# A change to a kernel

A Trainium2 kernel in raw Bass. Each change is traced through the code before it is run; then its result is given, and at the end why.

## The inputs

The reference program's inputs, by name, type and shape:

~~~text
x: float32 [4, 512, 512]
ctx_1024: float32 [4, 512, 256]
g_xattn: float32 [2]
g_ffn: float32 [2]
L0_xattn_in_proj_w: float32 [512, 256]
L0_xattn_conv_w: float32 [512, 4]
L0_xattn_conv_b: float32 [512]
L0_xattn_x_proj_w: float32 [48, 512]
L0_xattn_dt_proj_w: float32 [512, 16]
L0_xattn_dt_proj_b: float32 [512]
L0_xattn_A_log: float32 [512, 16]
L0_xattn_D: float32 [512]
L0_ffn_gate_weight: float32 [16, 512]
L0_ffn_expert_bias: float32 [16]
L0_ffn_gate_proj: float32 [16, 256, 512]
L0_ffn_up_proj: float32 [16, 256, 512]
L0_ffn_down_proj: float32 [16, 512, 256]
L0_ffn_shared_gate: float32 [256, 512]
L0_ffn_shared_up: float32 [256, 512]
L0_ffn_shared_down: float32 [512, 256]
L1_xattn_in_proj_w: float32 [512, 256]
L1_xattn_conv_w: float32 [512, 1, 4]
L1_xattn_conv_b: float32 [512]
L1_xattn_x_proj_w: float32 [48, 512]
L1_xattn_dt_proj_w: float32 [512, 16]
L1_xattn_dt_proj_b: float32 [512]
L1_xattn_A_log: float32 [512, 16]
L1_xattn_D: float32 [512]
L1_ffn_base_w: float32 [512, 512]
L1_ffn_base_b: float32 [512]
L1_ffn_router_w: float32 [8, 512]
L1_ffn_router_b: float32 [8]
L1_ffn_lora_A: float32 [8, 512, 16]
L1_ffn_lora_B: float32 [8, 16, 512]
~~~

## The kernel

This version passes the check below. Parts that the changes do not touch are left out, as marked.

~~~python
from contextlib import ExitStack
import concourse.bass as bass
from concourse import mybir
F32 = mybir.dt.float32
I32 = mybir.dt.int32
U32 = mybir.dt.uint32
ALU = mybir.AluOpType
ACT = mybir.ActivationFunctionType
AX = mybir.AxisListType
P = 128
NB, L, D = 4, 512, 512
DM, NS, DR, DC = 256, 16, 16, 4
ET, QT, KC = D // P, L // P, DM // P
NT = NB * QT
NE, TOPK, NGRP, GKEEP, SCALING = 16, 4, 4, 2, 2.5
GSZ = NE // NGRP
INNER = 256
# ... lines 18 to 24 stand in the diff
EPS = 1e-5
CHC = DC + 3 + NS
C_CB, C_DB, C_D, C_A = DC, DC + 1, DC + 2, DC + 3
STAGES = 2 * NB
HS = 2 * NS
BODY = 4
# ... lines 31 to 37 stand in the diff
    with ExitStack() as ctx:
        def sb(name, shape, dt=F32):
            return ctx.enter_context(nc.sbuf_tensor(name, shape, dt))
        def sem(name):
            return ctx.enter_context(nc.semaphore(name))
        X = sb("x_res", [P, NT, D])
        Y = sb("y_scan", [P, NB, ET, L])
        DEL = sb("delta", [P, 2, ET, L])
        DU = sb("du", [P, 2, ET, L])
        DA = sb("decay", [P, 2, 2, L])
        W = sb("state", [P, 4, 2, L])
        BC = sb("bc_rows", [P, 4, 2, L])
        SW = sb("softplus_tmp", [P, ET, L])
        ZS = sb("z_gate", [P, QT, D])
        YSB = sb("expert_out", [P, RT, D])
        HB = sb("hidden", [P, 2, 2 * TILE])
        MW = sb("expert_w", [P, 2, WPK])
        CTX = sb("ctx_t", [P, KC, L])
        INW = sb("in_w", [P, KC, D])
        XPW = sb("xproj_w", [P, 2, ET, DR + 2 * NS])
        DTW = sb("dt_w", [DR + 2 * NS, D])
        CH = sb("chan", [P, 2, ET, CHC])
        AN = sb("neg_a", [P, 2, ET, NS])
        XDBL = sb("x_dbl", [DR + 2 * NS, L])
        ID = sb("ident", [P, P])
        US = sb("upper", [P, P])
        ON = sb("ones", [P, P])
# ... lines 65 to 67 left out
        TG = sb("tanh_gates", [P, 4])
# ... lines 69 to 71 left out
        RS = sb("rstd", [P, QT])
        NBI = sb("neg_mean_rstd", [P, QT])
        SC = sb("scores", [P, QT, NE])
        RK = sb("rank", [P, NT, NE])
        CW = sb("route_w", [P, NT, NE])
        SEL = sb("selected", [P, NT, NE])
# ... lines 78 to 84 stand in the diff
        XN, XNT = Y[:, 2], Y[:, 3]
        XS = ZS[:, 0:RT]
        XST = flat(ZS[:, RT:QT]).rearrange("p (k r) -> p k r", k=ET)
        HT = HB[:, :, :].rearrange("p s (i r) -> p s i r", i=IT)
        T1, T2 = flat(ZS[:, 0:2]), flat(ZS[:, 2:4])
        GK = [W[:, 0:2].rearrange("p a b n -> p (a b) n"), W[:, 2:4].rearrange("p a b n -> p (a b) n"),
              DA[:, :, :, :].rearrange("p a b n -> p (a b) n"),
              MW[:, 1, 0:QT * D].rearrange("p (q n) -> p q n", q=QT)]
# ... lines 93 to 99 stand in the diff
        XN1, XNT1 = [DEL[:, 0], DEL[:, 1]], [DU[:, 0], DU[:, 1]]
        MID, MIDT = BC[:, 0, 0:1].rearrange("p a (q n) -> p (a q) n", q=QT), BC[:, 1, 0]
        PS = ctx.enter_context(nc.psum_tensor("banks", [P, 8, 512], F32))
        PRE = [PS[:, 4], PS[:, 5]]
        AUX = [PS[:, 6], PS[:, 7]]
# ... lines 105 to 111 stand in the diff
        xn_t = xn_d.rearrange("(b q p) n -> b p q n", p=P, q=QT)
# ... lines 113 to 116 left out
        ld_inw, ld_dtw, ld_ffn1 = sem("ld_inw"), sem("ld_dtw"), sem("ld_ffn1")
        ctx_in, bc_stored = sem("ctx_in"), sem("bc_stored")
        bc_in = [sem(f"bc_in{u}") for u in range(BODY)]
        xn_stored, zero_filled = sem("xn_stored"), sem("zero_filled")
        staged = [sem(f"staged{i}") for i in range(2)]
        scattered = [sem(f"scattered{i}") for i in range(2)]
        tw_in = [sem(f"tw_in{i}") for i in range(2)]
        xs_in, ys_stored, out_stored = sem("xs_in"), sem("ys_stored"), sem("out_stored")
        gathered = [sem(f"gathered{q}") for q in range(QT)]
        masks, zeroed, a_ready, tg_ready, counts = sem("masks"), sem("zeroed"), sem("a_ready"), sem("tg_ready"), sem("counts")
# ... lines 127 to 133 stand in the diff
        var_ready, std_step, std_ready, zn_ready, zs_ready = sem("var_ready"), sem("std_step"), sem("std_ready"), sem("zn_ready"), sem("zs_ready")
        yg_done, yt_done, xacc = sem("yg_done"), sem("yt_done"), sem("xacc")
        xn_ready, xnt_done, xnt_ready = sem("xn_ready"), sem("xnt_done"), sem("xnt_ready")
        router_done, sc_ready, ranked = sem("router_done"), sem("sc_ready"), sem("ranked")
        counted, counts_read, slots_ready = sem("counted"), sem("counts_read"), sem("slots_ready")
        shgu_done, shsil_ready, shh_ready, shdown_done, shacc = (
            sem("shgu_done"), sem("shsil_ready"), sem("shh_ready"), sem("shdown_done"), sem("shacc"))
        xt_done, xst_ready, gu_done, sil_ready, h_ready = (
            sem("xt_done"), sem("xst_ready"), sem("gu_done"), sem("sil_ready"), sem("h_ready"))
        hg_ready, y_done, yev, dve_step = sem("hg_ready"), sem("y_done"), sem("yev"), sem("dve_step")
# ... lines 144 to 149 stand in the diff
            return s % 2 if s < NB else s - NB
        def shared_banks(b, it):
            return PRE if b == NB - 1 and it == 0 else AUX
# ... lines 153 to 160 left out
        def _(sp):
# ... lines 162 to 175 left out
            def load_bc(s, i, u):
# ... lines 177 to 179 left out
                sp.dma_start(BC[:, u, :, :], src.rearrange("a c l -> (a c) l").partition_broadcast(P)
                             ).then_inc(bc_in[u], 16)
            def scan_loads(s, turn):
                for u in range(BODY):
                    load_bc(s, turn, u)
            def zero_fill(c):
                sp.dma_start(xs_rows[:, bass.ds(c * per, per), :],
                             YSB[:, 0:1, :].to_broadcast([P, per, D])).then_inc(zero_filled, 16)
            def load_tile_w(j, slot):
                sp.wait_ge(y_done, j * 2 + (PRE_Y - 2))
                e = sp.value_load(TE[0:1, bass.ds(j, 1)] if not isinstance(j, int) else TE[0:1, j:j + 1],
                                  min_val=0, max_val=NE - 1)
                sp.dma_start(MW[:, slot, :], t["moe_w"][bass.ds(e, 1), :, :].rearrange("a p n -> p (a n)")
                             ).then_inc(tw_in[slot], 16)
            def load_tile_x(j):
                sp.wait_ge(xt_done, j)
                src = xs_t[bass.ds(j, 1)] if not isinstance(j, int) else xs_t[j:j + 1]
# ... lines 197 to 206 stand in the diff
            load_layer_dt(0)
            for layer in range(2):
                sp.dma_start(CH[:, layer], t[f"chan{layer}"].rearrange("(e p) n -> p e n", p=P)).then_inc(ld_chan, 16)
# ... lines 210 to 220 left out
            for s in range(FIRST_B):
# ... lines 222 to 228 left out
                if s < NB:
# ... lines 230 to 240 stand in the diff
            sp.wait_ge(xnt_done, QT * NB)
# ... lines 242 to 251 left out
            for i in range(2):
                sp.wait_ge(scattered[i], 16 * 2 * QT * TOPK)
            load_tile_x(0)
# ... lines 255 to 269 stand in the diff
                    load_bc(s, 0, u)
                with sp.Fori(0, TURNS - 1) as i:
                    tile_turn(s, i, False)
# ... lines 273 to 285 stand in the diff
            sp.wait_ge(out_stored, 16 * NB)
        @block.gpsimd
        def _(pool):
# ... lines 289 to 321 left out
            for s in range(FIRST_B):
# ... lines 323 to 326 left out
                for c in range(HPT):
# ... lines 328 to 330 left out
                    if c == 5:
# ... lines 332 to 338 stand in the diff
                    for k in range(TOPK):
# ... lines 340 to 342 left out
            for s in range(FIRST_B, STAGES):
# ... lines 344 to 346 left out
                for c in range(HPT):
                    mul_c(s, TURNS - 1, c)
                    if s + 1 < STAGES:
                        if c == 3:
                            step_round(s + 1)
                        if c == 4:
# ... lines 353 to 358 stand in the diff
                b, q = g // QT, g % QT
                if b:
                    pool.wait_ge(combined, TOPK * QT * (b - 1) + (TOPK - 1) * QT + q + 1)
                for k in range(TOPK):
# ... lines 363 to 368 stand in the diff
                sl = s % 2
                if s >= 2:
# ... lines 371 to 377 stand in the diff
                nc.scalar.activation(flat(DU[:, s % 2]), flat(DU[:, s % 2]), ACT.Silu).then_inc(u_ready, 1)
# ... lines 379 to 386 left out
            def step_abs(s, pair):
                if 2 <= s < NB + 2:
                    act.wait_ge(yt_done, QT * (s - 1))
                elif s == NB + 2:
                    act.wait_ge(scattered[0], 16 * 2 * QT * TOPK)
                elif s == NB + 3:
                    act.wait_ge(shgu_done, IT * NB)
# ... lines 394 to 401 stand in the diff
            def step_log(s):
                act.wait_ge(corr_ready, s + 1)
                nc.scalar.activation(flat(DEL[:, s % 2]), flat(DEL[:, s % 2]), ACT.Ln, bias=1.0).then_inc(ln_ready, 1)
# ... lines 405 to 411 left out
            def z_gate(f):
                act.wait_ge(zn_ready, 2 * f + 1)
                b = f % NB
                for q in range(QT):
                    ins = nc.scalar.activation(ZS[:, q, :], X[:, b * QT + q, :], ACT.Silu, bias=NBI[:, q:q + 1],
                                               scale=RS[:, q:q + 1])
                ins.then_inc(zs_ready, 1)
            def norm(f, xn):
                act.wait_ge(zn_ready, 2 * f + 2)
                if 0 < f < NB:
                    act.wait_ge(xn_stored, 16 * f)
                for q in range(QT):
                    nc.scalar.activation(xn[:, q, :], X[:, (f % NB) * QT + q, :], ACT.Identity, bias=NBI[:, q:q + 1],
                                         scale=RS[:, q:q + 1]).then_inc(xn_ready, 1)
# ... lines 426 to 442 left out
            def norm_t(f, xnt, ks):
                for k in ks:
                    act.wait_ge(xnt_done, ET * f + k + 1)
                    if 0 < f < NB:
                        act.wait_ge(shgu_done, IT * f)
                    nc.scalar.activation(xnt[:, k, :], AUX[k % 2], ACT.Copy).then_inc(xnt_ready, 1)
# ... lines 449 to 457 left out
            def tile_rows(j):
                act.wait_ge(xt_done, j + 1)
                if not isinstance(j, int) or j:
                    act.wait_ge(gu_done, j * 2)
                nc.scalar.activation(flat(XST), flat(XT), ACT.Copy).then_inc(xst_ready, 1)
            def tile_tanh(j, u, it):
                act.wait_ge(gu_done, j * 2 + it + 1)
                act.wait_ge(y_done, j * 2 + (PRE_Y - 2))
                nc.scalar.activation(HT[:, u % 2, it, :], PS[:, it, 0:TILE], ACT.Tanh, scale=0.5).then_inc(sil_ready, 1)
            def tile_out(j):
                act.wait_ge(ys_stored, j * 16 + PRE_YS)
                for r in range(RT):
                    act.wait_ge(y_done, j * 2 + (r + 1 + PRE_Y))
                    nc.scalar.activation(YSB[:, r, :], PS[:, 2 + r], ACT.Copy).then_inc(yev, 1)
# ... lines 472 to 493 left out
            for s in range(FIRST_B):
                f, p, g = s - 1, s + 1, s - 2
                act.wait_ge(delta_ready, s + 1)
                for c in range(HPT):
                    decay(s, 0, c)
                    if c == 1:
# ... lines 500 to 505 stand in the diff
                if s < NB:
                    with act.Fori(1, TURNS - 1) as i:
                        for c in range(HPT):
                            decay(s, i, c)
                turn = TURNS - 1 if s < NB else 1
# ... lines 511 to 528 stand in the diff
                        if s < NB:
# ... lines 530 to 532 left out
                            rstd_exp(2 * s)
# ... lines 534 to 541 stand in the diff
                for c in range(HPT):
                    decay(NB, i, c)
            act.wait_ge(w_free, HS * FIRST_B + PRE_W)
            nc.scalar.activation(flat(Y[:, 0]), flat(PS[:, 0:4]), ACT.Copy).then_inc(y4_ready, 1)
            tile_rows(0)
            def tile_turn(s, i, prep):
                for u in range(BODY):
# ... lines 549 to 560 stand in the diff
                        conv_silu(s + 1)
                    if prep == 2 and u < 2:
# ... lines 563 to 567 left out
                    if prep == 2 and u == 3:
                        seed(s + 1)
# ... lines 570 to 580 stand in the diff
                    rstd(2 * f)
# ... lines 582 to 596 left out
        def _(pe):
            def in_proj(s, pair):
                pe.wait_ge(ctx_in, 16 * (s + 1))
                pe.wait_ge(ld_inw, 16 * (lay(s) + 1))
# ... lines 601 to 610 stand in the diff
                pe.wait_ge(u_ready, s + 1)
                pe.wait_ge(ld_proj, 32)
                for et in range(ET):
                    mm = nc.tensor.matmul(PRE[0][0:DR + 2 * NS, :], XPW[:, lay(s), et, :], DU[:, s % 2, et, :],
                                          start=(et == 0), stop=(et == ET - 1))
                mm.then_inc(xproj_done, 1)
            def dt_proj(s, pair):
# ... lines 618 to 626 stand in the diff
                for et in range(ET):
                    nc.tensor.matmul(PS[:, et], ID[:, :], Y[:, yslot(s), et, :], start=True, stop=True)
            def sum_state(s, i, c):
                pe.wait_ge(mulc_done, i * HPT + (HS * s + c + 1 + PRE_MULC))
                for m in range(2):
                    mm = nc.tensor.matmul(PS[:, 2 * (c % 2) + m], ID[:, :], W[:, c % 4, m, :],
                                          start=False, stop=True, skip_group_check=True)
                mm.then_inc(w_free, 1)
            def y_transposes(f, y, lts):
                pe.wait_ge(yg_done, f + 1)
                for lt in lts:
                    if lt >= 2:
                        pe.wait_ge(xacc, QT * f + lt - 1)
                    for et in range(ET):
                        mm = nc.tensor.transpose(AUX[lt % 2][:, et * P:(et + 1) * P], y[:, et, lt * P:(lt + 1) * P], ID[:, :])
                    mm.then_inc(yt_done, 1)
            def norm_transposes(f, xn, ks):
                pe.wait_ge(xn_ready, QT * (f + 1))
                for k in ks:
                    if k >= 2:
                        pe.wait_ge(xnt_ready, ET * f + k - 1)
                    for q in range(QT):
                        mm = nc.tensor.transpose(AUX[k % 2][:, q * P:(q + 1) * P], xn[:, q, k * P:(k + 1) * P], ID[:, :])
                    mm.then_inc(xnt_done, 1)
# ... lines 651 to 657 left out
            def shared_in(b, it):
                pe.wait_ge(ld_shared, 16)
                if b == NB - 1 and it == 0:
                    pe.wait_ge(dt_read, ET * (NB + 2))
                elif b == NB - 1:
                    pe.wait_ge(counts_read, 1)
                elif it:
                    pe.wait_ge(shh_ready, IT * b + it)
                else:
                    pe.wait_ge(sc_ready, b + 1)
                for g in range(2):
                    for k in range(ET):
                        at = g * WGU + k * INNER + it * P
                        mm = nc.tensor.matmul(shared_banks(b, it)[g], MW[:, 0, at:at + P], XNT[:, k, :], start=(k == 0), stop=(k == ET - 1))
                mm.then_inc(shgu_done, 1)
# ... lines 673 to 680 left out
            def tile_transposes(j):
                pe.wait_ge(xs_in, j * 16 + 16)
                if not isinstance(j, int) or j:
                    pe.wait_ge(xst_ready, j)
                for k in range(ET):
                    for r in range(RT):
                        mm = nc.tensor.transpose(XT[:, k, r * P:(r + 1) * P], XS[:, r, k * P:(k + 1) * P], ID[:, :])
                mm.then_inc(xt_done, 1)
            def tile_in(j, u, half):
                pe.wait_ge(tw_in[u % 2], half * 16 + 16)
                pe.wait_ge(xst_ready, j + 1)
                for it in range(IT):
                    pe.wait_ge(h_ready, j * 2 + (it - 1 + PRE_H))
                    for g in range(2):
                        for k in range(ET):
                            at = g * WGU + k * INNER + it * P
                            mm = nc.tensor.matmul(PS[:, it, g * TILE:(g + 1) * TILE], MW[:, u % 2, at:at + P], XST[:, k, :],
# ... lines 698 to 711 stand in the diff
            for pair in range(2):
                in_proj(0, pair)
# ... lines 714 to 717 left out
            for s in range(FIRST_B):
                f, p, g = s - 1, s + 1, s - 2
# ... lines 720 to 734 stand in the diff
                        pe.wait_ge(xacc, QT * (f + 1))
# ... lines 736 to 741 left out
                turn = TURNS - 1 if s < NB else 1
# ... lines 743 to 760 stand in the diff
                        in_proj(p + 1, 0)
# ... lines 762 to 771 left out
            pe.wait_ge(shacc, QT * NB)
            tile_transposes(0)
            pe.wait_ge(y4_ready, 1)
# ... lines 775 to 782 stand in the diff
                    if prep == 1 and u == 3:
                        x_proj(s + 1)
                    if prep == 2 and u < 2:
# ... lines 786 to 813 stand in the diff
                        for k in range(ET):
# ... lines 815 to 826 stand in the diff
            def link(ins):
                steps[0] += 1
                ins.then_inc(dve_step, 1)
                dve.wait_ge(dve_step, steps[0])
            def conv(s, pair):
                sl = s % 2
                for m, j in enumerate(range(DC - 2, -1, -1)):
                    for h in range(2):
                        et, sh = 2 * pair + h, DC - 1 - j
                        if m == 0:
                            dve.wait_ge(tap_first, ET * s + et + 1)
# ... lines 838 to 844 stand in the diff
                dve.wait_ge(e_ready, 1)
                nc.vector.tensor_scalar(sw, dl, 1.0, -1.0, ALU.add, ALU.add).then_inc(w1_ready, 1)
# ... lines 847 to 870 left out
            def scan_add(f, lts, gate):
                for lt in lts:
                    dve.wait_ge(yt_done, QT * f + lt + 1)
                    xr = X[:, (f % NB) * QT + lt, :]
                    nc.vector.scalar_tensor_tensor(out=xr, in0=AUX[lt % 2], scalar=TG[:, gate:gate + 1], in1=xr, op0=ALU.mult,
                                                   op1=ALU.add).then_inc(xacc, 1)
# ... lines 877 to 890 left out
            def route(b):
# ... lines 892 to 929 left out
                nc.vector.tensor_tensor(cw, cw, tot.unsqueeze(2).to_broadcast([P, QT, NE]), ALU.mult).then_inc(ranked, 1)
            def slots():
                n2 = NT * NE
# ... lines 933 to 940 stand in the diff
                dve.wait_ge(counted, 1)
# ... lines 942 to 963 left out
                for k in range(TOPK):
                    link(nc.vector.tensor_scalar(is_k, RK[:, :, :], float(k), None, ALU.is_equal))
                    link(nc.vector.tensor_tensor(part, is_k, slot, ALU.mult))
                    link(nc.vector.reduce_sum(slk[:, k, :], part, AX.X))
# ... lines 968 to 977 stand in the diff
                u, h = c // 2, c % 2
                if h == 0:
                    dve.wait_ge(bc_in[u], i * 16 + 16 * (NS // BODY * s + 1))
                dve.wait_ge(w_free, i * (2 * BODY) + (HS * s + c + PRE_W - 3))
                nc.vector.tensor_tensor(W[:, c % 4], DU[:, s % 2, 2 * h:2 * h + 2, :], bcast2(BC[:, u, 0, :]),
                                        ALU.mult).then_inc(mulb_done, 1)
# ... lines 984 to 1001 left out
            def tile_hidden(j, u, it):
                h = HT[:, u % 2, it, :]
                dve.wait_ge(sil_ready, j * 2 + it + 1)
                nc.vector.scalar_tensor_tensor(out=h, in0=h, scalar=1.0, in1=PS[:, it, 0:TILE], op0=ALU.add,
                                               op1=ALU.mult).then_inc(hg_ready, 1)
                dve.wait_ge(hg_ready, j * 2 + it + 1)
                nc.vector.tensor_tensor(h, h, PS[:, it, TILE:2 * TILE], ALU.mult).then_inc(h_ready, 1)
# ... lines 1009 to 1014 left out
            def shared_add(b, qs):
                for q in qs:
                    dve.wait_ge(shdown_done, QT * b + q + 1)
                    xr = X[:, b * QT + q, :]
                    nc.vector.scalar_tensor_tensor(out=xr, in0=shared_out_bank(b, q), scalar=TG[:, 2:3], in1=xr, op0=ALU.mult,
                                                   op1=ALU.add).then_inc(shacc, 1)
# ... lines 1021 to 1032 left out
            for s in range(FIRST_B):
                f, p, g = s - 1, s + 1, s - 2
                dve.wait_ge(du_ready, s + 1)
                mul_b(s, 0, 0)
# ... lines 1037 to 1058 stand in the diff
                        conv(p, 1)
                if g >= 0:
                    shared_add(g, (2, 3))
                if s < NB:
                    with dve.Fori(1, TURNS - 1) as i:
                        mul_b(s, i, 0)
# ... lines 1065 to 1073 stand in the diff
                        dve.wait_ge(ld_x[s], 16)
# ... lines 1075 to 1096 left out
            def tile_turn(s, i, prep):
                mul_b(s, i, 0)
                for u in range(BODY):
# ... lines 1100 to 1106 stand in the diff
                        if h and c >= 2:
# ... lines 1108 to 1114 left out
            for s in range(FIRST_B, STAGES):
# ... lines 1116 to 1131 stand in the diff
                        nc.vector.scalar_tensor_tensor(out=xr, in0=GK[q][:, k, :], scalar=CWK[:, k, g:g + 1], in1=xr,
                                                       op0=ALU.mult, op1=ALU.add).then_inc(combined, 1)
# ... lines 1134 to 1143 left out
            def lora_gates(b):
# ... lines 1145 to 1159 left out
                nc.vector.tensor_tensor(
# ... lines 1161 to 1166 stand in the diff
                    nc.vector.scalar_tensor_tensor(out=xr, in0=PS[:, q], scalar=TG[:, 3:4], in1=xr, op0=ALU.mult,
                                                   op1=ALU.add).then_inc(x_final, 1)
            for b in range(NB + 1):
# ... lines 1170 to 1178 left out
                if l >= 0:
# ... lines 1180 to 1192 stand in the diff
    c = np.ascontiguousarray
    out = {"x": c(f["x"]), "ctxT": c(f["ctx_1024"].reshape(NB * L, DM).T),
# ... lines 1195 to 1205 left out
        rows = [w.transpose(0, 2, 1).reshape(n, ET, P, INNER).transpose(0, 2, 1, 3).reshape(n, P, WGU) for w in (gate, up)]
        rows.append(down.transpose(0, 2, 1).reshape(n, IT, P, D).transpose(0, 2, 1, 3).reshape(n, P, IT * D))
        return np.concatenate(rows, axis=2)
# ... lines 1209 to 1232 left out
~~~

## The check

Each version is built for the chip and then run in the instruction-level simulator with its race detector on. The run must end, and the outputs must be finite and agree with the reference within bounds. A version can fail by a data race, a semaphore race, a deadlock, NaN or inf, wrong values, a read of memory that it has not written, or a refusal by the build. The simulator fills memory that was never written with NaN and refuses most reads of bytes that still belong to an earlier tile.

## Change 1, to the kernel above

~~~diff
--- before.py
+++ after.py
@@ -18,7 +18,7 @@
 IT = INNER // P
 TILE = 256
 RT = TILE // P
-NTILE = NB * L * TOPK // TILE + NE
+NTILE = (NB * L * TOPK + NE * (TILE - 1)) // TILE
 WGU = ET * INNER
 WPK = 2 * WGU + IT * D
 E1, RANK1, LSCALE = 8, 16, 2.0
@@ -31,7 +31,7 @@
 TURNS = NS // BODY
 HPT = 2 * BODY
 FIRST_B = NB + 1
-TPS = NTILE // (STAGES - FIRST_B)
+TPS = -(-NTILE // (STAGES - FIRST_B))
 BIG = 3.0e38
 PRE_SCAN, PRE_MULC, PRE_W, PRE_H, PRE_Y, PRE_YEV, PRE_YS = 4, 8, 4, 2, 4, 2, 16
 def build(nc, t):
@@ -78,7 +78,7 @@
         SM = sb("small", [P, 8, QT * NE])
         SLU = sb("slots", [P, TOPK, NT], U32)
         CWK = sb("slot_w", [P, TOPK, NT])
-        TE = sb("tile_expert", [P, NTILE + 1], I32)
+        TE = sb("tile_expert", [P, NTILE], I32)
         def flat(ap):
             return ap.rearrange("p a b -> p (a b)")
         ST = SM[:, 7, 0:QT * 6].rearrange("p (q s) -> p q s", s=6)
@@ -93,7 +93,7 @@
         BW = MW[:, 0, 0:ET * D].rearrange("p (k n) -> p k n", k=ET)
         LA = MW[:, 0, ET * D:ET * D + ET * P].rearrange("p (k n) -> p k n", k=ET)
         LB = MW[:, 0, ET * D + ET * P:ET * D + ET * P + D]
-        BB = SW[0:1, 0, :]
+        BB = SW[:, 0, :]
         DAS = [DA[:, 0], DA[:, 1]] + [
             MW[:, 1, a * 2 * L:(a + 1) * 2 * L].rearrange("p (m n) -> p m n", m=2) for a in range(2)]
         STAGED = [XN, MW[:, 1, 0:QT * D].rearrange("p (q n) -> p q n", q=QT)]
@@ -105,7 +105,7 @@
         XT = flat(PS[:, 6:8]).rearrange("p (k r) -> p k r", k=ET)
         bc_d = nc.dram_tensor("bc_d", (STAGES, 2 * NS, L), F32, kind="Internal").ap()
         xn_d = nc.dram_tensor("xn_d", (NB * L, D), F32, kind="Internal").ap()
-        xs_d = nc.dram_tensor("xs_d", ((NTILE + 1) * TILE, D), F32, kind="Internal").ap()
+        xs_d = nc.dram_tensor("xs_d", ((NTILE) * TILE, D), F32, kind="Internal").ap()
         ys_d = nc.dram_tensor("ys_d", (NTILE * TILE, D), F32, kind="Internal").ap()
         xs_t = xs_d.rearrange("(j r p) n -> j p r n", p=P, r=RT)
         ys_t = ys_d.rearrange("(j r p) n -> j p r n", p=P, r=RT)
@@ -127,7 +127,7 @@
         inproj_done, tap_first, conv_step, u_ready = sem("inproj_done"), sem("tap_first"), sem("conv_step"), sem("u_ready")
         xproj_done, xdbl_ready, dt_done, dt_read = sem("xproj_done"), sem("xdbl_ready"), sem("dt_done"), sem("dt_read")
         e_ready, w1_ready, corr_ready, ln_ready = sem("e_ready"), sem("w1_ready"), sem("corr_ready"), sem("ln_ready")
-        relu_added = sem("relu_added")
+        relu_added, bias_ready, bias_added = sem("relu_added"), sem("bias_ready"), sem("bias_added")
         delta_ready, seed_ready, du_ready = sem("delta_ready"), sem("seed_ready"), sem("du_ready")
         da_ready, mulb_done, scan_done = sem("da_ready"), sem("mulb_done"), sem("scan_done")
         mulc_done, w_free, seeded, y4_ready = sem("mulc_done"), sem("w_free"), sem("seeded"), sem("y4_ready")
@@ -144,6 +144,8 @@
         combined, logit_done, exp_ready, shift_ready = sem("combined"), sem("logit_done"), sem("exp_ready"), sem("shift_ready")
         mid_done, midg_ready, midt_done, midt_ready, ffn_done, x_final = (
             sem("mid_done"), sem("midg_ready"), sem("midt_done"), sem("midt_ready"), sem("ffn_done"), sem("x_final"))
+        def pre_bank(s, et):
+            return PS[:, et] if s == 0 else PRE[et % 2]
         def lay(s):
             return s // NB
         def yslot(s):
@@ -197,10 +199,10 @@
                 sp.dma_start(XS, src.rearrange("a p r n -> p (a r) n")).then_inc(xs_in, 16)
             def store_tile(j):
                 sp.wait_ge(yev, j * 2 + (2 + PRE_YEV))
-                dst = ys_t[bass.ds(j, 1)]
+                dst = ys_t[bass.ds(j, 1)] if not isinstance(j, int) else ys_t[j:j + 1]
                 sp.dma_start(dst.rearrange("a p r n -> p (a r) n"), YSB[:, :, :]).then_inc(ys_stored, 16)
-            rows = (NTILE + 1) * TILE // P
-            per = rows // 14
+            rows = (NTILE) * TILE // P
+            per = rows // (4 * NB)
             xs_rows = xs_d.rearrange("(c p) n -> p c n", p=P)
             load_layer_in(0)
             load_ctx(0)
@@ -230,11 +232,11 @@
                     zero_fill(4 * s)
                 with sp.Fori(1, TURNS - 1) as i:
                     scan_loads(s, i)
-                    if s < NB - 1:
+                    if s < NB:
                         zero_fill(i + 4 * s)
                 if s < NB:
                     scan_loads(s, TURNS - 1)
-                    zero_fill(4 * s + (3 if s < NB - 1 else 1))
+                    zero_fill(4 * s + 3)
                 if s:
                     sp.wait_ge(xn_ready, QT * s)
                     sp.dma_start(xn_t[s - 1], XN).then_inc(xn_stored, 16)
@@ -255,15 +257,17 @@
             def tile_turn(s, i, last):
                 for u in range(BODY):
                     j = i * BODY + (TPS * (s - FIRST_B) + u)
-                    load_tile_x(j + 1)
-                    load_tile_w(j + 1, (u + 1) % 2)
+                    if not isinstance(j, int) or j < NTILE - 1:
+                        load_tile_x(j + 1)
+                        load_tile_w(j + 1, (u + 1) % 2)
                     if u:
                         store_tile(j - 1)
                     if u == 0:
                         load_bc(s, i, BODY - 1)
                     elif not last:
                         load_bc(s, i + 1, u - 1)
-                store_tile(i * BODY + (TPS * (s - FIRST_B) + BODY - 1))
+                if not isinstance(j, int) or j < NTILE:
+                    store_tile(j)
             for s in range(FIRST_B, STAGES):
                 sp.wait_ge(bc_stored, 16 * (s + 1))
                 for u in range(BODY - 1):
@@ -273,13 +277,14 @@
                 if s + 2 < STAGES:
                     load_ctx(s + 2)
                 tile_turn(s, TURNS - 1, True)
+            sp.wait_ge(y_done, 2 * NTILE + PRE_Y)
             for i in range(2):
-                sp.wait_ge(tw_in[i], 16 * (NTILE // 2 + 1 - i))
+                sp.wait_ge(tw_in[i], 16 * ((NTILE - i) // 2))
             sp.dma_start(BW, t["base_wT"].rearrange("(k p) n -> p k n", p=P)).then_inc(ld_ffn1, 16)
             sp.dma_start(LA, t["loraA"].rearrange("(k p) n -> p k n", p=P)).then_inc(ld_ffn1, 16)
             sp.dma_start(LB, t["loraB"]).then_inc(ld_ffn1, 16)
             sp.wait_ge(du_ready, STAGES)
-            sp.dma_start(BB, t["base_b"]).then_inc(ld_ffn1, 16)
+            sp.dma_start(BB, t["base_b"][0, :].partition_broadcast(P)).then_inc(ld_ffn1, 16)
             for b in range(NB):
                 sp.wait_ge(x_final, QT * (b + 1))
                 sp.dma_start(out_t[b], X[:, b * QT:(b + 1) * QT, :]).then_inc(out_stored, 16)
@@ -332,7 +337,7 @@
                         step_relu(s + 1)
                         step_sum(s + 1)
             pool.wait_ge(slots_ready, 2)
-            pool.wait_ge(zero_filled, 16 * 14)
+            pool.wait_ge(zero_filled, 16 * 4 * NB)
             for b in range(NB):
                 pool.wait_ge(staged[b % 2], 16 * (b // 2 + 1))
                 for q in range(QT):
@@ -353,6 +358,11 @@
                             step_relu(s + 1)
                         if c == 5:
                             step_sum(s + 1)
+            def add_bias(b):
+                pool.wait_ge(bias_ready, 1)
+                pool.wait_ge(xn_ready, QT * (NB + b + 1))
+                xr = X[:, b * QT:(b + 1) * QT, :]
+                nc.gpsimd.tensor_tensor(xr, xr, BB.unsqueeze(1).to_broadcast([P, QT, D]), ALU.add).then_inc(bias_added, 1)
             pool.wait_ge(w_free, HS * STAGES + PRE_W)
             pool.wait_ge(ys_stored, 16 * NTILE + PRE_YS)
             for g in range(NT):
@@ -363,6 +373,9 @@
                     nc.gpsimd.indirect_dma_start(
                         out=GK[q][:, k, :], out_offset=None, in_=ys_d,
                         in_offset=bass.IndirectOffsetOnAxis(ap=SLU[:, k, g:g + 1], axis=0)).then_inc(gathered[q], 16)
+                if q == QT - 1 and b:
+                    add_bias(b - 1)
+            add_bias(NB - 1)
         @block.scalar
         def _(act):
             def conv_tap(s, pair):
@@ -371,7 +384,7 @@
                     act.wait_ge(scan_done, HS * (s - 1) + PRE_SCAN)
                 for et in (2 * pair, 2 * pair + 1):
                     act.wait_ge(inproj_done, ET * s + et + 1)
-                    nc.scalar.activation(DU[:, sl, et, :], PRE[et % 2], ACT.Identity, bias=CH[:, lay(s), et, C_CB:C_CB + 1],
+                    nc.scalar.activation(DU[:, sl, et, :], pre_bank(s, et), ACT.Identity, bias=CH[:, lay(s), et, C_CB:C_CB + 1],
                                          scale=CH[:, lay(s), et, DC - 1:DC]).then_inc(tap_first, 1)
             def conv_silu(s):
                 act.wait_ge(conv_step, 3 * ET * (s + 1))
@@ -394,8 +407,8 @@
                 for et in (2 * pair, 2 * pair + 1):
                     act.wait_ge(dt_done, ET * s + et + 1)
                     bias = CH[:, lay(s), et, C_DB:C_DB + 1]
-                    nc.scalar.activation(DEL[:, s % 2, et, :], PRE[et % 2], ACT.Abs, bias=bias)
-                    nc.scalar.activation(Y[:, yslot(s), et, :], PRE[et % 2], ACT.Relu, bias=bias).then_inc(dt_read, 1)
+                    nc.scalar.activation(DEL[:, s % 2, et, :], pre_bank(s, et), ACT.Abs, bias=bias)
+                    nc.scalar.activation(Y[:, yslot(s), et, :], pre_bank(s, et), ACT.Relu, bias=bias).then_inc(dt_read, 1)
             def step_exp(s):
                 act.wait_ge(dt_read, ET * (s + 1))
                 nc.scalar.activation(flat(DEL[:, s % 2]), flat(DEL[:, s % 2]), ACT.Exp, scale=-1.0).then_inc(e_ready, 1)
@@ -500,6 +513,8 @@
                         conv_tap(p, 0)
                         if g >= 0:
                             shared_tanh(g, 1)
+                    if c == 3 and f >= 0:
+                        z_gate(f)
                     if c == 6:
                         conv_tap(p, 1)
                 conv_silu(p)
@@ -511,18 +526,19 @@
                 x_dbl(p)
                 if f >= 0:
                     rstd(2 * f + 1)
-                    norm(f, XN)
                 for c in range(HPT):
                     decay(s, turn, c)
+                    if c == 1 and f >= 0:
+                        norm(f, XN)
                     if c == 2:
                         step_abs(p, 0)
-                        if f >= 0:
-                            norm_t(f, XNT, (0, 1))
                     if c == 3:
                         step_abs(p, 1)
                         step_exp(p)
                         if f >= 0:
-                            norm_t(f, XNT, (2, 3))
+                            norm_t(f, XNT, (0, 1))
+                    if c == 4 and f >= 0:
+                        norm_t(f, XNT, (2, 3))
                     if c == 5:
                         if f >= 0:
                             route_exp(f)
@@ -534,8 +550,6 @@
                     if c == 6 and 0 <= f < NB - 1:
                         shared_tanh(f, 0)
                 seed(p)
-                if s < NB:
-                    z_gate(s)
             for it in range(IT):
                 shared_tanh(NB - 1, it)
             with act.Fori(2, TURNS) as i:
@@ -549,12 +563,18 @@
                     j = i * BODY + (TPS * (s - FIRST_B) + u)
                     if prep == 2 and u == 0:
                         x_dbl(s + 1)
+                    more = not isinstance(j, int) or j < NTILE - 1
+                    here = more or j < NTILE
                     decay(s, i, 2 * u)
-                    tile_tanh(j, u, 0)
+                    if here:
+                        tile_tanh(j, u, 0)
                     decay(s, i, 2 * u + 1)
-                    tile_tanh(j, u, 1)
-                    tile_rows(j + 1)
-                    tile_out(j)
+                    if here:
+                        tile_tanh(j, u, 1)
+                    if more:
+                        tile_rows(j + 1)
+                    if here:
+                        tile_out(j)
                     if prep == 1 and u < 2:
                         conv_tap(s + 1, u)
                     if prep == 1 and u == 3:
@@ -570,11 +590,13 @@
             for s in range(FIRST_B, STAGES):
                 act.wait_ge(delta_ready, s + 1)
                 prep = s + 1 < STAGES
-                with act.Fori(0, TURNS - 2 if prep else TURNS) as i:
+                with act.Fori(0, TURNS - 2 if prep else TURNS - 1) as i:
                     tile_turn(s, i, 0)
                 if prep:
                     tile_turn(s, TURNS - 2, 1)
-                    tile_turn(s, TURNS - 1, 2)
+                tile_turn(s, TURNS - 1, 2 if prep else 0)
+            act.wait_ge(ld_ffn1, 16 * 4)
+            nc.scalar.activation(BB, BB, ACT.Copy, scale=TG[:, 3:4]).then_inc(bias_ready, 1)
             for b in range(NB + 1):
                 f, l = NB + b, b - 1
                 if b < NB:
@@ -601,10 +623,10 @@
                 if s:
                     pe.wait_ge(dt_read, ET * s)
                 for et in (2 * pair, 2 * pair + 1):
-                    if pair:
+                    if pair and s:
                         pe.wait_ge(conv_step, 3 * ET * s + 4 + et - 1)
                     for k in range(KC):
-                        mm = nc.tensor.matmul(PRE[et % 2], INW[:, k, et * P:(et + 1) * P], CTX[:, k, :],
+                        mm = nc.tensor.matmul(pre_bank(s, et), INW[:, k, et * P:(et + 1) * P], CTX[:, k, :],
                                               start=(k == 0), stop=(k == KC - 1))
                     mm.then_inc(inproj_done, 1)
             def x_proj(s):
@@ -618,9 +640,9 @@
                 pe.wait_ge(xdbl_ready, s + 1)
                 pe.wait_ge(ld_dtw, 16 * (lay(s) + 1))
                 for et in (2 * pair, 2 * pair + 1):
-                    if pair:
+                    if pair and s:
                         pe.wait_ge(dt_read, ET * s + et - 1)
-                    nc.tensor.matmul(PRE[et % 2], DTW[2 * NS:, et * P:(et + 1) * P], XDBL[2 * NS:, :],
+                    nc.tensor.matmul(pre_bank(s, et), DTW[2 * NS:, et * P:(et + 1) * P], XDBL[2 * NS:, :],
                                      start=True, stop=True).then_inc(dt_done, 1)
             def sum_skip(s):
                 pe.wait_ge(seed_ready, s + 1)
@@ -698,14 +720,16 @@
                                                   start=(k == 0), stop=(k == ET - 1))
                     mm.then_inc(gu_done, 1)
             def tile_out(j, u):
-                pe.wait_ge(h_ready, j * 2 + (2 + PRE_H))
-                for r in range(RT):
-                    pe.wait_ge(yev, j * 2 + (r - 1 + PRE_YEV))
-                    for it in range(IT):
+                for it in range(IT):
+                    pe.wait_ge(h_ready, j * 2 + (it + 1 + PRE_H))
+                    for r in range(RT):
+                        if it == 0:
+                            pe.wait_ge(yev, j * 2 + (r - 1 + PRE_YEV))
                         at = 2 * WGU + it * D
                         mm = nc.tensor.matmul(PS[:, 2 + r], HT[:, u % 2, it, r * P:(r + 1) * P], MW[:, u % 2, at:at + D],
                                               start=(it == 0), stop=(it == IT - 1))
-                    mm.then_inc(y_done, 1)
+                        if it == IT - 1:
+                            mm.then_inc(y_done, 1)
             pe.sem_inc(w_free, PRE_W)
             pe.sem_inc(y_done, PRE_Y)
             pe.wait_ge(masks, 6)
@@ -720,15 +744,16 @@
                 if g >= 0:
                     shared_out(g, (0, 1))
                 if f >= 0:
-                    if g >= 0:
-                        pe.wait_ge(shacc, QT * g + 2)
-                    y_transposes(f, Y[:, yslot(f)], (0, 1))
+                    pe.wait_ge(yg_done, f + 1)
                 sum_skip(s)
                 for c in range(HPT):
                     sum_state(s, 0, c)
-                    if c == 1:
-                        if f >= 0:
-                            y_transposes(f, Y[:, yslot(f)], (2, 3))
+                    if c == 1 and f >= 0:
+                        if g >= 0:
+                            pe.wait_ge(shacc, QT * g + 2)
+                        y_transposes(f, Y[:, yslot(f)], (0, 1))
+                    if c == 2 and f >= 0:
+                        y_transposes(f, Y[:, yslot(f)], (2, 3))
                     if c == 3:
                         in_proj(p, 1)
                     if c == 5 and g >= 0:
@@ -743,18 +768,18 @@
                 dt_proj(p, 0)
                 for c in range(HPT):
                     sum_state(s, turn, c)
-                    if c == 0 and f >= 0:
-                        if g >= 0:
-                            pe.wait_ge(shacc, QT * (g + 1))
-                        norm_transposes(f, XN, (0, 1))
                     if c == 1:
                         dt_proj(p, 1)
                         if f >= 0:
-                            norm_transposes(f, XN, (2, 3))
+                            if g >= 0:
+                                pe.wait_ge(shacc, QT * (g + 1))
+                            norm_transposes(f, XN, (0, 1))
+                    if c == 2 and f >= 0:
+                        norm_transposes(f, XN, (2, 3))
                     if c == 3 and f >= 0:
                         route(f, XNT, GW, NE, router_done)
-                    if c == 4 and 0 <= f < NB - 1:
-                        shared_in(f, 0)
+                        if f < NB - 1:
+                            shared_in(f, 0)
                     if c == 5 and 0 <= f < NB - 1:
                         shared_in(f, 1)
                     if c == 6 and s < NB:
@@ -775,8 +800,11 @@
             def tile_turn(s, i, prep):
                 for u in range(BODY):
                     j = i * BODY + (TPS * (s - FIRST_B) + u)
+                    if isinstance(j, int) and j >= NTILE:
+                        break
                     tile_in(j, u, i * 2 + (TPS // 2 * (s - FIRST_B) + u // 2))
-                    tile_transposes(j + 1)
+                    if not isinstance(j, int) or j < NTILE - 1:
+                        tile_transposes(j + 1)
                     tile_out(j, u)
                     if prep == 1 and u < 2:
                         in_proj(s + 1, u)
@@ -786,28 +814,44 @@
                         dt_proj(s + 1, u)
             for s in range(FIRST_B, STAGES):
                 prep = s + 1 < STAGES
-                with pe.Fori(0, TURNS - 2 if prep else TURNS) as i:
+                with pe.Fori(0, TURNS - 2 if prep else TURNS - 1) as i:
                     tile_turn(s, i, 0)
                 if prep:
                     tile_turn(s, TURNS - 2, 1)
-                    tile_turn(s, TURNS - 1, 2)
+                tile_turn(s, TURNS - 1, 2 if prep else 0)
             pe.wait_ge(ld_ffn1, 16 * 4)
-            pe.wait_ge(xst_ready, NTILE + 1)
+            pe.wait_ge(xst_ready, NTILE)
             pe.wait_ge(yev, 2 * NTILE + PRE_YEV)
+            def base(b, q):
+                xnt = XNT1[b % 2]
+                for k in range(ET):
+                    nc.tensor.matmul(PS[:, q], xnt[:, k, q * P:(q + 1) * P], BW[:, k, :], start=(k == 0),
+                                     stop=(k == ET - 1))
             for b in range(NB + 1):
                 f, l = NB + b, b - 1
                 if l >= 0:
+                    if l:
+                        pe.wait_ge(x_final, QT * l)
+                    base(l, 0)
+                    base(l, 1)
                     pe.wait_ge(midg_ready, l + 1)
                     for q in range(QT):
                         mm = nc.tensor.transpose(PRE[1][:, q * P:(q + 1) * P], MID[:, q, :], ID[:, :])
                     mm.then_inc(midt_done, 1)
+                if b < NB:
+                    y_transposes(f, Y[:, b], (0, 1))
+                if l >= 0:
+                    base(l, 2)
+                if b < NB:
+                    y_transposes(f, Y[:, b], (2, 3))
+                if l >= 0:
+                    base(l, 3)
                     pe.wait_ge(midt_ready, l + 1)
                     for q in range(QT):
                         nc.tensor.matmul(PS[:, q], MIDT[:, q * P:(q + 1) * P], LB, start=False, stop=True,
                                          skip_group_check=True).then_inc(ffn_done, 1)
                 if b < NB:
                     xnt = XNT1[b % 2]
-                    y_transposes(f, Y[:, b], range(QT))
                     norm_transposes(f, XN1[b % 2], range(ET))
                     route(f, xnt, R1, E1, logit_done)
                     for q in range(QT):
@@ -815,12 +859,6 @@
                             mm = nc.tensor.matmul(PRE[0][:, q * P:(q + 1) * P], xnt[:, k, q * P:(q + 1) * P], LA[:, k, :],
                                                   start=(k == 0), stop=(k == ET - 1))
                     mm.then_inc(mid_done, 1)
-                    if b:
-                        pe.wait_ge(x_final, QT * b)
-                    for q in range(QT):
-                        for k in range(ET):
-                            nc.tensor.matmul(PS[:, q], xnt[:, k, q * P:(q + 1) * P], BW[:, k, :], start=(k == 0), stop=False)
-                        nc.tensor.matmul(PS[:, q], ON[0:1, :], BB, start=False, stop=True)
         @block.vector
         def _(dve):
             steps = [0]
@@ -838,7 +876,7 @@
                         else:
                             dve.wait_ge(conv_step, 3 * ET * s + 6 * pair + 2 * (m - 1) + h + 1)
                         nc.vector.scalar_tensor_tensor(
-                            out=DU[:, sl, et, sh:], in0=PRE[h][:, 0:L - sh], scalar=CH[:, lay(s), et, j:j + 1],
+                            out=DU[:, sl, et, sh:], in0=pre_bank(s, et)[:, 0:L - sh], scalar=CH[:, lay(s), et, j:j + 1],
                             in1=DU[:, sl, et, sh:], op0=ALU.mult, op1=ALU.add).then_inc(conv_step, 1)
             def step_first():
                 dl, sw, relu = flat(DEL[:, 0]), flat(SW[:, :, :]), flat(Y[:, yslot(0)])
@@ -933,8 +971,8 @@
                 by_e = lambda a: T1[:, a * n2:(a + 1) * n2].rearrange("p (e t) -> p e t", e=NE)
                 ct, ci, ex = by_e(0), by_e(1), by_e(2)
                 reset = T1[:, 3 * n2:4 * n2]
-                count, rows = SM[:, 6, 0:NTILE + 1], SM[:, 5, 0:8]
-                link(nc.vector.tensor_tensor_scan(count, ON[:, 0:NTILE + 1], ON[:, 0:NTILE + 1], 0.0, ALU.mult, ALU.add))
+                count, rows = SM[:, 6, 0:NTILE], SM[:, 5, 0:8]
+                link(nc.vector.tensor_tensor_scan(count, ON[:, 0:NTILE], ON[:, 0:NTILE], 0.0, ALU.mult, ALU.add))
                 link(nc.vector.tensor_scalar(rows, count[:, 0:8], -1.0, float(TILE), ALU.add, ALU.mult))
                 link(nc.vector.memset(reset, 1.0))
                 nc.vector.memset(reset.rearrange("p (e t) -> p e t", e=NE)[:, :, 0:1], 0.0)
@@ -968,10 +1006,10 @@
                     link(nc.vector.tensor_tensor(part, is_k, CW[:, :, :], ALU.mult))
                     link(nc.vector.reduce_sum(CWK[:, k, :], part, AX.X))
                 nc.vector.tensor_copy(SLU[:, :, :], slk).then_inc(slots_ready, 1)
-                ends = T1[:, 0:(NTILE + 1) * NE].rearrange("p (j e) -> p j e", e=NE)
-                link(nc.vector.tensor_tensor(ends, upto.unsqueeze(1).to_broadcast([P, NTILE + 1, NE]),
-                                             count.unsqueeze(2).to_broadcast([P, NTILE + 1, NE]), ALU.is_lt))
-                num = SM[:, 7, 0:NTILE + 1]
+                ends = T1[:, 0:(NTILE) * NE].rearrange("p (j e) -> p j e", e=NE)
+                link(nc.vector.tensor_tensor(ends, upto.unsqueeze(1).to_broadcast([P, NTILE, NE]),
+                                             count.unsqueeze(2).to_broadcast([P, NTILE, NE]), ALU.is_lt))
+                num = SM[:, 7, 0:NTILE]
                 link(nc.vector.reduce_sum(num, ends, AX.X))
                 nc.vector.tensor_scalar(TE[:, :], num, float(NE - 1), None, ALU.min).then_inc(slots_ready, 1)
             def mul_b(s, i, c):
@@ -1037,22 +1075,21 @@
                 for c in range(HPT):
                     if c == 3:
                         scan(s, 0, c)
-                        if 0 <= g:
-                            shared_add(g, (0, 1))
                         if f >= 0:
                             dve.wait_ge(w_free, HS * s + PRE_W)
                             scan_gate(f, Y[:, yslot(f)], flat(PS[:, 0:4]))
+                        if 0 <= g:
+                            shared_add(g, (0, 1))
                         conv(p, 0)
-                        if f >= 0:
-                            scan_add(f, (0, 1), 0)
                         mul_b(s, 0, c + 1)
                     else:
                         half(s, 0, c)
-                    if c == 1 and g >= 0:
+                    if c == 2 and g >= 0:
                         shared_hidden(g, 1)
                     if c == 4 and f >= 0:
+                        scan_add(f, (0, 1), 0)
+                    if c == 5 and f >= 0:
                         scan_add(f, (2, 3), 0)
-                    if c == 5 and f >= 0:
                         dve.wait_ge(xacc, QT * (f + 1))
                         stats(f)
                     if c == 6:
@@ -1065,9 +1102,9 @@
                         for c in range(HPT):
                             half(s, i, c)
                 turn = TURNS - 1 if s < NB else 1
-                mul_b(s, turn, 0)
                 if f >= 0:
                     norm_bias(2 * f + 1)
+                mul_b(s, turn, 0)
                 for c in range(HPT):
                     half(s, turn, c)
                     if c == 3 and s < NB:
@@ -1100,7 +1137,8 @@
                     j = i * BODY + (TPS * (s - FIRST_B) + u)
                     for h in range(2):
                         c = 2 * u + h
-                        tile_hidden(j, u, h)
+                        if not isinstance(j, int) or j < NTILE:
+                            tile_hidden(j, u, h)
                         if h and c >= 3:
                             add_y(s, i, c - 3)
                         half(s, i, c)
@@ -1116,16 +1154,17 @@
                 dve.wait_ge(du_ready, s + 1)
                 dve.wait_ge(w_free, HS * s + PRE_W)
                 prep = s + 1 < STAGES
-                with dve.Fori(0, TURNS - 2 if prep else TURNS) as i:
+                with dve.Fori(0, TURNS - 2 if prep else TURNS - 1) as i:
                     tile_turn(s, i, 0)
                 if prep:
                     tile_turn(s, TURNS - 2, 1)
-                    tile_turn(s, TURNS - 1, 2)
+                tile_turn(s, TURNS - 1, 2 if prep else 0)
             def combine(b):
-                for k in range(TOPK):
-                    for q in range(QT):
+                steps_kq = [(k, q) for q in range(QT) for k in range(TOPK)] if b == 0 else [
+                    (k, q) for k in range(TOPK) for q in range(QT)]
+                for n, (k, q) in enumerate(steps_kq):
                         if k:
-                            dve.wait_ge(combined, TOPK * QT * b + QT * (k - 1) + q + 1)
+                            dve.wait_ge(combined, TOPK * QT * b + n - (QT if b else 1) + 1)
                         else:
                             dve.wait_ge(gathered[q], 16 * TOPK * (b + 1))
                         xr, g = X[:, b * QT + q, :], b * QT + q
@@ -1161,6 +1200,7 @@
                     MID.rearrange("p q (e r) -> p (q e) r", r=RANK1), PRE[0].rearrange("p (n r) -> p n r", r=RANK1),
                     SM[:, 3, 0:QT * E1].unsqueeze(2).to_broadcast([P, QT * E1, RANK1]), ALU.mult).then_inc(midg_ready, 1)
             def lora_add(b):
+                dve.wait_ge(bias_added, b + 1)
                 for q in range(QT):
                     dve.wait_ge(ffn_done, QT * b + q + 1)
                     xr = X[:, b * QT + q, :]
@@ -1180,13 +1220,12 @@
                     lora_gates(l)
                 if b < NB:
                     scan_gate(f, Y[:, b], flat(Y[:, b]))
-                if l >= 0:
-                    lora_add(l)
-                if b < NB:
                     scan_add(f, range(QT), 1)
                     dve.wait_ge(xacc, QT * (f + 1))
                     stats(b)
                     norm_bias(2 * f + 1)
+                if l >= 0:
+                    lora_add(l)
 def _layouts(a):
     import numpy as np
     f = {k: np.asarray(v) for k, v in a.items()}
~~~

### Trace

1. The diff, in order.
   - `NTILE` becomes `(NB*L*TOPK + NE*(TILE-1))//TILE`, and `TPS` becomes a ceiling. `TE`, `xs_d`, `count`, `ends` and `num` lose their extra entry.
   - `BB` widens to 128 partitions. New semaphores are `bias_ready` and `bias_added`.
   - `pre_bank` puts stage 0 in banks 0 to 3.
   - SP: `store_tile` takes an int; `rows`, `per` and the calls of `zero_fill` change; tile guards appear; there is a wait on `y_done`, a new `tw_in` count and a broadcast load of `BB`.
   - Pool: the `zero_filled` wait becomes 16 * 4 * NB, and `add_bias` is new.
   - ACT: `z_gate`, `norm` and `norm_t` move; tile guards; `BB` is scaled by `TG[:, 3:4]`.
   - PE: waits under `pair and s`, a reordered `tile_out`, moved transposes, a `break`, and `base` moved to the next trip without the ones-row bias matmul.
   - DVE: `scan_gate`, `shared_add`, `scan_add`, `combine` and `lora_add` are reordered.

2. Tile counts. 4*512*4 = 8192 routed rows; 8192 + 16*255 = 12272; 12272 // 256 = 47. The old value was 32 + 16 = 48. A sum of 16 ceilings cannot exceed 47, so the slots fit. `TPS` = ceil(47/3) = 16, hence j runs 0..47 over three stages of 4 turns by 4, and j = 47 is surplus.

3. Is j = 47 consistently dropped? The last turn is now always traced with an int. At s = 7, i = 3: u = 2 gives j = 46, where SP loads nothing further, PE runs `tile_in` and `tile_out` without `tile_transposes(47)`, and ACT skips `tile_rows(47)`. At u = 3, PE breaks, SP stores j - 1 = 46, and ACT and DVE skip the tile while keeping `decay` and `half`. The PE loop body holds no scan sum, so the break drops only tile work. `xst_ready` ends at 47, as `pe.wait_ge(xst_ready, NTILE)` asks.

4. `tw_in`: slot 0 serves j = 0,2,..,46, which is 24 loads; the new wait asks (47-0)//2 = 23. Can `BW` overwrite the slot early? `sp.wait_ge(y_done, 2 * NTILE + PRE_Y)` stands first, and tile 46 waited for half*16+16 = 24*16 with half = 6+16+1 = 23. The last load and its use are both over, so this closes.

5. Zero fill. Old: rows = 49*256/128 = 98, per = 98//14 = 7, and 14*7 = 98, full cover. New: rows = 47*2 = 94, per = 94 // 16 = 5. Calls: s = 0 gives c = 0, 1, 2, 3; s = 3 gives 12, 13, 14, 15. Sixteen calls of 5 row groups cover 0..79. Each writes `xs_rows[:, bass.ds(c * per, per), :]`; the last is c = 15, groups 75..79. Groups 80..93, which are rows 10240..12031 or tiles 40..46, receive no zeros.

6. Does another writer cover those rows? The pool's scatter writes only rows named by the slots: 8192 in all, packed per expert from a 256-row boundary. The padding behind an expert's last row is written by nobody else. For rows 10240..12031 to be fully written, the experts would have to reach tile 46 with no padding there. Reaching 47 tiles takes 12032 - 8192 = 3840 padding rows; with at most 255 per expert, every expert has padding, including the last one, which owns tile 46. With fewer tiles in use, tile 46 is wholly unwritten. So tile 46 has unwritten rows for any routing.

7. Are they read? `load_tile_x(j + 1)` runs for every j < NTILE - 1, thus up to tile 46, with no test on the number of tiles in use. `XS` receives the rows, `tile_transposes` moves them to `XT`, ACT copies them to `XST`, and gate and up matmuls, `Tanh` and the store to `ys_d` follow. Memory never written holds NaN in the simulator, so the load into `XS` meets NaN. `xs_d` is an Internal tensor that only the fill and the scatter write.

8. Does the gather shield the output? `SLU` names only filled slots, so wholly unused tiles are not gathered. A part-filled tile among 40..46 mixes NaN rows with real ones; if the transpose is an identity matmul (`out = in.T @ identity` in the Trainium skill's TensorE page), a NaN row spoils its whole 128-row block, since NaN times 0 is NaN. In either case NaN is met on the way.

9. Stage 0 banks. `pre_bank(0, et)` uses banks 0..3, one per et, so the dropped pair waits guarded a reuse that no longer exists. `dt_proj(0)` rewrites these banks only after `xdbl_ready`, behind `x_proj`'s `u_ready`, behind all conv taps. `sum_skip(0)` waits for `seed_ready`, which follows the delta work. Closed.

10. Scan reorder. PE now waits `yg_done` f+1 before `sum_skip(s)`, protecting banks 0..3 while `scan_gate` reads them. Could DVE need a sum first? Before `scan_gate` it issues `mul_b` up to c = 3, waiting HS*s + 3 + 4 - 3 = HS*s + 4, all of the earlier stage. `mul_b` c = 4 needs HS*s + 5 and comes after the gate. No cycle. `scan_add` (0,1) at c = 4 follows transposes issued after PE's c = 1, and the (2,3) pair waits for it.

11. `combine(0)` with q outer: step n with k > 0 waits `combined` >= n, its predecessor. The pool's reuse of `GK[q]` waits 13+q; q is finished at 4(q+1), which is 4, 8, 12, 16 against 13, 14, 15, 16. Safe.

12. Bias. `BB` is loaded after `du_ready` reaches 8, scaled by ACT after `ld_ffn1` 64, and added by Pool after `bias_ready` and after `norm` read X. `lora_add` waits `bias_added`. Pool works on SBUF only. DVE issues `lora_add(l)` after `norm_bias`, and `add_bias(l)` needs only the earlier norm, so no cycle shows. `base` stays ordered by `x_final`.

13. Weighing. The 14 unfilled row groups of step 5 are certain on every schedule and for every routing; no race or cycle found ranks above them. The forecast is NaN from the padding of tiles 40..46 appearing in the tile pipeline; the underlying read is of unwritten DRAM, but it would surface as NaN.

Verdict before the run: it produces NaN or inf (chance of passing: 8 in 100).

### Result

The version produced NaN or inf.

~~~text
NonfiniteError: xs_d has 128000 nan elements, 97.65625%
~~~

## Trying a fix

Step 5 found it. The message's `xs_d` has 128000 NaN elements, 250 rows of 512; its 97.65625% makes the read 131072 elements, one tile of 256 rows. The repair tried here is to fill all 94 groups in sixteen calls without passing the end of the shortened tensor.

~~~diff
--- before.py
+++ after.py
@@ -186,6 +186,7 @@
                     load_bc(s, turn, u)
             def zero_fill(c):
-                sp.dma_start(xs_rows[:, bass.ds(c * per, per), :],
-                             YSB[:, 0:1, :].to_broadcast([P, per, D])).then_inc(zero_filled, 16)
+                n = min(per, rows - c * per) if isinstance(c, int) else per
+                sp.dma_start(xs_rows[:, bass.ds(c * per, n), :],
+                             YSB[:, 0:1, :].to_broadcast([P, n, D])).then_inc(zero_filled, 16)
             def load_tile_w(j, slot):
                 sp.wait_ge(y_done, j * 2 + (PRE_Y - 2))
@@ -203,5 +204,5 @@
                 sp.dma_start(dst.rearrange("a p r n -> p (a r) n"), YSB[:, :, :]).then_inc(ys_stored, 16)
             rows = (NTILE) * TILE // P
-            per = rows // (4 * NB)
+            per = -(-rows // (4 * NB))
             xs_rows = xs_d.rearrange("(c p) n -> p c n", p=P)
             load_layer_in(0)
~~~

`per` becomes 6. Calls 0 to 14 fill groups 0 to 89, and call 15, whose `c` is a Python int, fills the last four, 90 to 93. Calls with a loop register end at group 89 at most, so none leaves the tensor. The count stays at sixteen, matching the pool's wait. The remaining risk is a fault in the reordered scan, the bias path or the last tile turn that the NaN hid; the waits printed there appear to close. Chance of passing: 77 in 100.

The patched version passed the check.

The run confirms that filling the last 14 groups removes the NaN; it passed in the simulator, and the patched version was not run on a chip. The patch cures the fault: calls 0 to 14 write six groups each and call 15 writes four. It adds no wait and keeps the shortened `xs_d`.

## Why change 1 failed

`per = rows // (4 * NB)` rounds down, so a fixed number of equal chunks covers the buffer only when the division is exact. That is arithmetic in the code, and the check states that unwritten memory holds NaN. Before the change 98 // 14 = 7 divided exactly, and 14 * 7 = 98 filled the whole buffer.

Chip harm is unclear. The padding rows would hold old DRAM bytes, and the gather takes routed rows only. Whether an old NaN would spoil neighbouring rows in the fp32 transpose is left open here.

The trace in hindsight. Step 5 decided it. Step 6 holds, since no other write covers all of these rows, and so does the part of step 7 that says every tile is loaded.

Step 12 is false in "`add_bias(l)` needs only the earlier norm": it also has `pool.wait_ge(bias_ready, 1)`, and on the Pool queue it stands behind gathers that wait on `combined`.

Step 10 rests on the left-out body of `half`, and step 9 on the left-out lines that raise `seed_ready`. The NaN's course after the load, in steps 7 and 8, was not shown, since the message names `xs_d` itself. The trace named no second fault; the patched version keeps the tile guards, bank changes and reorderings of steps 3, 4 and 9 to 12, and the check accepted them.

To carry over. When a buffer's size changes and its fill is cut into equal chunks, multiply chunk count by chunk size and compare with the rows that are read: a floor division that was exact before may leave a tail unwritten.
